# A change to a kernel

A Trainium2 kernel in Tile. Each change is traced through the code before it is run; then its result is given, and at the end why.

## The reference

~~~python
import numpy as np
import jax
import jax.numpy as jnp
def _softmax(x, axis=-1):
    return jax.nn.softmax(x, axis=axis)
def _gelu(x):
    return jax.nn.gelu(x, approximate=True)
def _silu(x):
    return jax.nn.silu(x)
def _sigmoid(x):
    return jax.nn.sigmoid(x)
def _layernorm(x, axis=-1, eps=1e-5):
    m = jnp.mean(x, axis=axis, keepdims=True)
    v = jnp.var(x, axis=axis, keepdims=True)
    return (x - m) / jnp.sqrt(v + eps)
def _scatter_add(tgt, idx, src, axis=0):
    return tgt.at[idx].add(src)
def _segment_sum(src, seg, n):
    return jax.ops.segment_sum(src, seg, n)
kernel_name = 'mk_adj_preln_d2_adj_256_8bd7a6'
def setup_inputs(seed: int = 0):
    np.random.seed(seed)
    _w = jnp.asarray
    def _rec_inputs():
        import jax
        import jax.numpy as jnp
        _gk = jax.random.key(seed)
        x = -0.0002928 + 1 * jax.random.normal(jax.random.fold_in(_gk, 1), (16, 1024, 256), jnp.float32)
        _a = jax.random.bernoulli(jax.random.fold_in(_gk, 2), 0.00390625, (1024, 1024))
        _a = jnp.logical_or(_a, jnp.swapaxes(_a, -1, -2))
        _a = jnp.logical_or(_a, jnp.eye(1024, dtype=bool))
        _af = _a.astype(jnp.float32)
        _af = _af * jax.random.uniform(jax.random.fold_in(_gk, 3), (1024, 1024), jnp.float32, 0.05, 5.06092)
        adj = _af
        return x, adj
    x, adj = _rec_inputs()
    def _L0_gnn_setup():
        import jax, jax.numpy as jnp
        import numpy as np
        HEADS = 4
        key = jax.random.key(seed)
        k1, k2, k3 = jax.random.split(key, 3)
        B, N, C = (16, 1024, 256)
        x = jax.random.normal(k1, (B, N, C), dtype=jnp.float32)
        para = jnp.ones((1, C, 32, 32), dtype=jnp.float32)
        adj = jax.random.normal(k2, (N, N), dtype=jnp.float32)
        kv_w = jax.random.normal(k3, (C, 2 * C), dtype=jnp.float32) * 0.02
        return {'x': x, 'para': para, 'adj': adj, 'kv_w': kv_w}
    _L0_gnn_all = _L0_gnn_setup()
    _L0_gnn_in = {k: v for k, v in _L0_gnn_all.items() if k in ('para', 'kv_w', )}
    del _L0_gnn_all
    def _L1_gnn_setup():
        import jax, jax.numpy as jnp
        import numpy as np
        EPS = 1e-05
        def _batchnorm(x, gamma, beta):
            mu = jnp.mean(x, axis=0)
            var = jnp.var(x, axis=0)
            return (x - mu) * jax.lax.rsqrt(var + EPS) * gamma + beta
        key = jax.random.key(seed)
        ks = jax.random.split(key, 4)
        b, n, d, h, o = (32, 2048, 256, 512, 256)
        features = jax.random.normal(ks[0], (b, n, d), dtype=jnp.float32)
        A = jax.random.uniform(ks[1], (n, n), dtype=jnp.float32)
        lim1 = float(np.sqrt(6.0 / (d + h)))
        W1 = jax.random.uniform(ks[2], (h, d), minval=-lim1, maxval=lim1, dtype=jnp.float32)
        b1 = jnp.zeros((h,), jnp.float32)
        lim2 = float(np.sqrt(6.0 / (h + o)))
        W2 = jax.random.uniform(ks[3], (o, h), minval=-lim2, maxval=lim2, dtype=jnp.float32)
        b2 = jnp.zeros((o,), jnp.float32)
        g1 = jnp.ones((h,), jnp.float32)
        be1 = jnp.zeros((h,), jnp.float32)
        g2 = jnp.ones((o,), jnp.float32)
        be2 = jnp.zeros((o,), jnp.float32)
        return {'features': features, 'A': A, 'W1': W1, 'b1': b1, 'g1': g1, 'be1': be1, 'W2': W2, 'b2': b2, 'g2': g2, 'be2': be2}
    _L1_gnn_all = _L1_gnn_setup()
    _L1_gnn_in = {k: v for k, v in _L1_gnn_all.items() if k in ('W1', 'b1', 'g1', 'be1', 'W2', 'b2', 'g2', 'be2', )}
    del _L1_gnn_all
    return {
        "x": x,
        "adj": adj,
        "L0_gnn_para": _L0_gnn_in["para"],
        "L0_gnn_kv_w": _L0_gnn_in["kv_w"],
        "L1_gnn_W1": _L1_gnn_in["W1"],
        "L1_gnn_b1": _L1_gnn_in["b1"],
        "L1_gnn_g1": _L1_gnn_in["g1"],
        "L1_gnn_be1": _L1_gnn_in["be1"],
        "L1_gnn_W2": _L1_gnn_in["W2"],
        "L1_gnn_b2": _L1_gnn_in["b2"],
        "L1_gnn_g2": _L1_gnn_in["g2"],
        "L1_gnn_be2": _L1_gnn_in["be2"],
    }
def reference(x, adj, L0_gnn_para, L0_gnn_kv_w, L1_gnn_W1, L1_gnn_b1, L1_gnn_g1, L1_gnn_be1, L1_gnn_W2, L1_gnn_b2, L1_gnn_g2, L1_gnn_be2):
    import jax
    import jax.numpy as jnp
    def _L0_gnn_ref(x, para, adj, kv_w):
        import jax, jax.numpy as jnp
        import numpy as np
        HEADS = 4
        B, N, C = x.shape
        h = HEADS
        hd = C // h
        fea = jnp.transpose(x, (0, 2, 1))
        c_adj = jnp.mean(fea, axis=1)
        diff = c_adj[:, None, :] - c_adj[:, :, None]
        A = jnp.abs(jnp.abs(jax.nn.sigmoid(diff) - 0.5) - 0.5) * 2.0
        A_s = (A + jnp.transpose(A, (0, 2, 1))) * 0.5
        Wg = adj[None, :, :] * A_s
        g = jnp.einsum('bcn,bnm->bcm', fea, Wg)
        g = jax.nn.relu(g * para.reshape(1, C, N))
        q = jnp.transpose(g, (0, 2, 1)).reshape(B, N, h, hd).transpose(0, 2, 1, 3)
        kv = (x @ kv_w).reshape(B, N, 2, h, hd).transpose(2, 0, 3, 1, 4)
        k, v = (kv[0], kv[1])
        scale = (1.0 + 1e-06) / (np.sqrt(hd) + 1e-06)
        attn = jax.nn.softmax(jnp.einsum('bhnd,bhmd->bhnm', q, k) * scale, axis=-1)
        out = jnp.einsum('bhnm,bhmd->bhnd', attn, v)
        return out.transpose(0, 2, 1, 3).reshape(B, N, C)
    def _L1_gnn_ref(features, A, W1, b1, g1, be1, W2, b2, g2, be2):
        import jax, jax.numpy as jnp
        import numpy as np
        EPS = 1e-05
        def _batchnorm(x, gamma, beta):
            mu = jnp.mean(x, axis=0)
            var = jnp.var(x, axis=0)
            return (x - mu) * jax.lax.rsqrt(var + EPS) * gamma + beta
        b, n, d = features.shape
        A_norm = A + jnp.eye(n, dtype=A.dtype)
        deg = jnp.sum(A_norm, axis=0) + jnp.sum(A_norm, axis=1) - jnp.diagonal(A_norm)
        dinv = jax.lax.rsqrt(deg)
        A_hat = A_norm * dinv[:, None] * dinv[None, :]
        agg = jnp.einsum('nm,bmd->bnd', A_hat, features)
        x = agg.reshape(-1, d)
        h = jax.nn.relu(_batchnorm(x @ W1.T + b1, g1, be1))
        out = h @ W2.T + b2
        out = _batchnorm(out, g2, be2)
        return out.reshape(b, n, -1)
    h = jnp.maximum(_layernorm(x, axis=-1), 0.0)
    x = x + _L0_gnn_ref(h, L0_gnn_para, adj, L0_gnn_kv_w)
    h = jnp.maximum(_layernorm(x, axis=-1), 0.0)
    x = x + _L1_gnn_ref(h, adj, L1_gnn_W1, L1_gnn_b1, L1_gnn_g1, L1_gnn_be1, L1_gnn_W2, L1_gnn_b2, L1_gnn_g2, L1_gnn_be2)
    return x
~~~

## The kernel

This version passes the check below. Parts that the changes do not touch are left out, as marked.

~~~python
import math
from contextlib import ExitStack
import concourse.bass as bass
import concourse.tile as tile
from concourse import mybir
from concourse._compat import with_exitstack
from concourse.masks import make_identity
F32 = mybir.dt.float32
AF = mybir.ActivationFunctionType
ALU = mybir.AluOpType
AX = mybir.AxisListType
PSUM = bass.MemoryType.PSUM
DRAM = bass.MemoryType.DRAM
P = 128
HEADS = 4
EPS = 1e-5
@with_exitstack
def gnn_two_layers_kernel(
    ctx: ExitStack,
    tc: tile.TileContext,
    x: bass.AP,
    adj: bass.AP,
    adj_t: bass.AP,
    para: bass.AP,
    kv_w: bass.AP,
    w1_t: bass.AP,
    w2_t: bass.AP,
    vecs: bass.AP,
    out: bass.AP,
):
    nc = tc.nc
    B, N, C = x.shape
    H1 = w1_t.shape[1]
    NT = N // P
    CC = C // P
    HC = H1 // P
    HD = C // HEADS
    FB = 512
# ... lines 39 to 44 stand in the diff
    ident = const.tile([P, P], F32, name="ident")
    make_identity(nc, ident)
    neg_half = const.tile([P, NT], F32, name="neg_half")
    nc.gpsimd.memset(neg_half, -0.5)
    vec = const.tile([P, 18], F32, name="vec")
    nc.sync.dma_start(out=vec, in_=vecs)
    b1, g1, be1 = (vec[:, i * HC : (i + 1) * HC] for i in range(3))
    b2, g2, be2 = (vec[:, 3 * HC + i * CC : 3 * HC + (i + 1) * CC] for i in range(3))
    stats1 = const.tile([P, HC, B * NH, 6], F32, name="stats1")
# ... lines 54 to 120 stand in the diff
            rstd, shift, tmp = (sm[:, i, :] for i in range(3))
            for t in range(NT):
                nc.vector.bn_stats(st6[:, t, :], src[:, t, :])
                nc.vector.bn_aggr(mv[:, t, :], st6[:, t, :])
            rsqrt(rstd, mv[:, :, 1], EPS, tmp)
# ... lines 126 to 134 stand in the diff
                    src[:, t, :],
# ... lines 136 to 202 stand in the diff
                            kvw[:, k, j * P : (j + 1) * P],
                            ht[:, k, g * FB : (g + 1) * FB],
                            start=(k == 0),
# ... lines 206 to 215 stand in the diff
                        nc.tensor.matmul(
                            pv[:, j, :],
                            ht[:, k, t * P : (t + 1) * P],
                            kvw[:, k, C : 2 * C],
# ... lines 220 to 291 stand in the diff
                            h[:, t, k * P : (k + 1) * P],
                            aht[:, t, g * FB : (g + 1) * FB],
# ... lines 294 to 309 stand in the diff
                    y = p2.tile([P, FB], F32, tag="y", name=f"y_{i}_{j}")
# ... lines 311 to 347 stand in the diff
        io = st.enter_context(tc.tile_pool(name="io", bufs=3))
        ps = st.enter_context(tc.tile_pool(name="ps", bufs=4, space=PSUM))
        def affine(stats, gamma, beta, n, name):
            mv = wp.tile([P, n, 2], F32, name=f"mv_{name}")
            sm = wp.tile([P, 4, n], F32, name=f"sm_{name}")
            for j in range(n):
                nc.vector.bn_aggr(mv[:, j, :], stats[:, j].rearrange("p a s -> p (a s)"))
            s, sh, rstd, tmp = (sm[:, i, :] for i in range(4))
            rsqrt(rstd, mv[:, :, 1], EPS, tmp)
            nc.vector.tensor_mul(s, rstd, gamma)
            nc.vector.tensor_mul(sh, mv[:, :, 0], s)
            nc.vector.tensor_sub(sh, beta, sh)
            return s, sh
        w2 = wp.tile([P, HC, C], F32, name="w2")
        nc.sync.dma_start(out=w2, in_=w2_t.rearrange("(k p) c -> p k c", p=P))
        s1, sh1 = affine(stats1, g1, be1, HC, "1")
        y2 = [yp.tile([P, CC, N], F32, name=f"y2_{b}") for b in range(B)]
        for i in range(B * NH):
            b, g = divmod(i, NH)
            y = io.tile([P, HC, FB], F32, tag="yin", name=f"yin_{i}")
            nc.sync.dma_start(out=y, in_=y1_d[i])
            for j in range(HC):
                nc.scalar.activation(
                    y[:, j, :], y[:, j, :], AF.Relu, bias=sh1[:, j : j + 1], scale=s1[:, j : j + 1]
                )
            for k in range(CC):
                pz = ps.tile([P, FB], F32, tag="pz", name=f"pz_{i}_{k}")
                for j in range(HC):
                    nc.tensor.matmul(
                        pz,
                        w2[:, j, k * P : (k + 1) * P],
                        y[:, j, :],
                        start=(j == 0),
                        stop=(j == HC - 1),
                    )
                dst = y2[b][:, k, g * FB : (g + 1) * FB]
                nc.vector.tensor_scalar_add(dst, pz, b2[:, k : k + 1])
                nc.vector.bn_stats(stats2[:, k, i, :], dst)
        s2, sh2 = affine(stats2, g2, be2, CC, "2")
        for b in range(B):
            xo = io.tile([P, NT, C], F32, tag="xo", name=f"xo_{b}")
            nc.sync.dma_start(out=xo, in_=x1_d[b])
            for k in range(CC):
                nc.scalar.activation(
                    y2[b][:, k, :],
                    y2[b][:, k, :],
                    AF.Identity,
                    bias=sh2[:, k : k + 1],
                    scale=s2[:, k : k + 1],
                )
            for g in range(NT // 2):
                pt = ps.tile([P, 2, C], F32, tag="pz", name=f"pt_{b}_{g}")
                for j in range(2):
                    t = 2 * g + j
                    for k in range(CC):
                        nc.tensor.transpose(
                            pt[:, j, k * P : (k + 1) * P], y2[b][:, k, t * P : (t + 1) * P], ident
                        )
                dst = xo[:, 2 * g : 2 * g + 2, :]
                nc.vector.tensor_add(dst, pt, dst)
            nc.gpsimd.dma_start(out=out[b].rearrange("(t p) c -> p t c", p=P), in_=xo)
def kernel(**inputs):
    import numpy as _np
    import concourse.bacc as _bacc
    from concourse.bass_utils import run_bass_kernel_spmd as _run
    a = {k: _np.asarray(v) for k, v in inputs.items()}
    B, N, C = a["x"].shape
    def columns(v):
        return v.reshape(-1, P).T
    arrays = {
        "x": a["x"],
        "adj": a["adj"],
        "adj_t": a["adj"].T,
        "para": a["L0_gnn_para"].reshape(C, N),
        "kv_w": a["L0_gnn_kv_w"],
        "w1_t": a["L1_gnn_W1"].T,
        "w2_t": a["L1_gnn_W2"].T,
        "vecs": _np.concatenate(
            [columns(a["L1_gnn_" + n]) for n in ("b1", "g1", "be1", "b2", "g2", "be2")], axis=1
        ),
# ... lines 428 to 430 left out
    args = [
        nc.dram_tensor(k, v.shape, mybir.dt.from_np(v.dtype), kind="ExternalInput").ap()
        for k, v in arrays.items()
    ]
    args.append(nc.dram_tensor("out_0_dram", (B, N, C), F32, kind="ExternalOutput").ap())
# ... lines 436 to 439 left out
~~~

## The check

Each version is built for the chip and then run in the instruction-level simulator with its race detector on. The run must end, and the outputs must be finite and agree with the reference within bounds. A version can fail by a data race, a semaphore race, a deadlock, NaN or inf, wrong values, a read of memory that it has not written, or a refusal by the build. The simulator fills memory that was never written with NaN and refuses most reads of bytes that still belong to an earlier tile. Tile gives a tile its slot at its first write; tiles of one tag take their slots in the order in which the code first writes them, while other ready work may be reordered; a deadlock over slots is found when the kernel is built.

## Change 1, to the kernel above

~~~diff
--- before.py
+++ after.py
@@ -39,6 +39,8 @@
     NH = N // FB
     QW = 256
     NQ = N // QW
+    TH = NT // 2
+    NG = NT // 2
     SCALE = (1.0 + 1e-06) / (math.sqrt(HD) + 1e-06)
     const = ctx.enter_context(tc.tile_pool(name="const", bufs=1))
     dram = ctx.enter_context(tc.tile_pool(name="dram", bufs=1, space=DRAM))
@@ -54,67 +56,92 @@
     stats2 = const.tile([P, CC, B * NH, 6], F32, name="stats2")
     x1_d = [dram.tile([P, NT, C], F32, name=f"x1_d{b}") for b in range(B)]
     y1_d = [dram.tile([P, HC, FB], F32, name=f"y1_d{i}") for i in range(B * NH)]
+    UNITS = B * CC * NH
+    seen = const.tile([P, 2, UNITS], F32, name="seen")
+    ones = const.tile([P, HD], F32, name="ones")
+    nc.gpsimd.memset(ones, 1.0)
     def rsqrt(dst, src, add, tmp):
         nc.gpsimd.tensor_scalar_add(tmp, src, add)
         nc.gpsimd.tensor_tensor(dst, tmp, neg_half[:, : dst.shape[1]], op=ALU.pow)
-    with ExitStack() as st:
-        big = st.enter_context(tc.tile_pool(name="big", bufs=1))
-        p1 = st.enter_context(tc.tile_pool(name="p1", bufs=1))
-        p2 = st.enter_context(tc.tile_pool(name="p2", bufs=2))
-        p3 = st.enter_context(tc.tile_pool(name="p3", bufs=3))
-        ps_sc = st.enter_context(tc.tile_pool(name="ps_sc", bufs=2, space=PSUM))
-        ps_tp = st.enter_context(tc.tile_pool(name="ps_tp", bufs=2, space=PSUM))
-        ps_mm = st.enter_context(tc.tile_pool(name="ps_mm", bufs=2, space=PSUM))
-        xs, hs, qs, ks, vs = {}, {}, {}, {}, {}
+    def layers(shifted):
+        kind = "s" if shifted else "f"
+        st = ExitStack()
+        big = st.enter_context(tc.tile_pool(name=f"big_{kind}", bufs=1))
+        p1 = st.enter_context(tc.tile_pool(name=f"p1_{kind}", bufs=1))
+        p2 = st.enter_context(tc.tile_pool(name=f"p2_{kind}", bufs=2))
+        p3 = st.enter_context(tc.tile_pool(name=f"p3_{kind}", bufs=3))
+        p4 = st.enter_context(tc.tile_pool(name=f"p4_{kind}", bufs=4))
+        p5 = st.enter_context(tc.tile_pool(name=f"p5_{kind}", bufs=5))
+        ps_sc = st.enter_context(tc.tile_pool(name=f"ps_sc_{kind}", bufs=2, space=PSUM))
+        ps_o = st.enter_context(tc.tile_pool(name=f"ps_o_{kind}", bufs=1, space=PSUM))
+        ps_mm = st.enter_context(tc.tile_pool(name=f"ps_mm_{kind}", bufs=3, space=PSUM))
+        xs, hs, hts, ats, qs, ks, vs = {}, {}, {}, {}, {}, {}, {}
+        def bank(name):
+            return ps_mm.tile([P, FB], F32, tag="mm", name=name)
         def load_x(b):
-            xs[b] = p2.tile([P, NT, C], F32, tag="x", name=f"x_{b}")
+            xs[b] = p3.tile([P, NT, C], F32, tag="x", name=f"x_{b}")
             nc.sync.dma_start(out=xs[b], in_=x[b].rearrange("(t p) c -> p t c", p=P))
+        def load_adj(q, th, name):
+            t = p3.tile([P, TH, QW], F32, tag="adj", name=name)
+            nc.sync.dma_start(
+                out=t,
+                in_=adj[th * TH * P : (th + 1) * TH * P, q * QW : (q + 1) * QW].rearrange(
+                    "(t p) m -> p t m", p=P
+                ),
+            )
+            return t
         load_x(0)
-        adj_sb = big.tile([P, NT, N], F32, name="adj_sb")
-        nc.sync.dma_start(out=adj_sb, in_=adj.rearrange("(t p) m -> p t m", p=P))
         kvw = big.tile([P, CC, 2 * C], F32, name="kvw")
         nc.sync.dma_start(out=kvw, in_=kv_w.rearrange("(k p) j -> p k j", p=P))
         para_sb = big.tile([P, CC, N], F32, name="para_sb")
         nc.sync.dma_start(out=para_sb, in_=para.rearrange("(k p) n -> p k n", p=P))
+        w1 = big.tile([P, CC, H1], F32, name="w1")
         aht = big.tile([P, NT, N], F32, name="aht")
-        nc.sync.dma_start(out=aht, in_=adj_t.rearrange("(t p) n -> p t n", p=P))
-        w1 = big.tile([P, CC, H1], F32, name="w1")
-        nc.sync.dma_start(out=w1, in_=w1_t.rearrange("(k p) j -> p k j", p=P))
+        rows = big.tile([P, NQ, NT], F32, name="rows")
         def broadcast_row(dst, col, name):
             for g in range(NT // 4):
                 cb = p1.tile([P, 4, P], F32, tag="cb", name=f"cb_{name}_{g}")
                 nc.vector.tensor_copy(
                     cb, col[:, 4 * g : 4 * g + 4].unsqueeze(2).to_broadcast([P, 4, P])
                 )
-                pt = ps_tp.tile([P, FB], F32, tag="tp", name=f"cbp_{name}_{g}")
+                pt = bank(f"cbp_{name}_{g}")
                 for j in range(4):
                     nc.tensor.transpose(pt[:, j * P : (j + 1) * P], cb[:, j, :], ident)
                 nc.scalar.copy(dst[:, g * FB : (g + 1) * FB], pt)
-                yield
+                yield 0.5
         def graph():
+            nc.sync.dma_start(out=w1, in_=w1_t.rearrange("(k p) j -> p k j", p=P))
+            for t in range(NT):
+                nc.sync.dma_start(
+                    out=aht[:, t, :], in_=adj_t.rearrange("(t p) n -> p t n", p=P)[:, t, :]
+                )
             sm = big.tile([P, 6, NT], F32, name="deg")
             row, diag, col, deg, tmp, dinv = (sm[:, i, :] for i in range(6))
-            nc.vector.tensor_reduce(row, adj_sb, AX.X, ALU.add)
+            nc.vector.tensor_reduce(row, rows.rearrange("p q t -> p t q"), AX.X, ALU.add)
+            yield 0.5
             for t in range(NT):
                 blk = aht[:, t, t * P : (t + 1) * P]
                 nc.vector.tensor_add(blk, blk, ident)
                 db = p1.tile([P, P], F32, tag="cb", name=f"db_{t}")
                 nc.vector.tensor_mul(db, blk, ident)
                 nc.vector.tensor_reduce(diag[:, t : t + 1], db, AX.X, ALU.add)
-            yield
-            nc.vector.tensor_reduce(col, aht, AX.X, ALU.add)
+                nc.vector.tensor_reduce(col[:, t : t + 1], aht[:, t, :], AX.X, ALU.add)
+                yield 1.0
             nc.vector.tensor_add(deg, col, row)
             nc.vector.tensor_sub(deg, deg, diag)
             rsqrt(dinv, deg, 1.0, tmp)
-            yield
+            yield 2.0
             dbc = p1.tile([P, N], F32, tag="cbc", name="dbc")
             yield from broadcast_row(dbc, dinv, "deg")
             for t in range(NT):
                 nc.vector.scalar_tensor_tensor(
                     aht[:, t, :], aht[:, t, :], dinv[:, t : t + 1], dbc, op0=ALU.mult, op1=ALU.mult
                 )
-            yield
-        def norm_relu(src, tag, b, acc=None):
+                yield 1.0
+        csums = {}
+        def norm_relu(b, first):
+            tag = "a" if first else "b"
+            src = xs[b]
             st6 = p2.tile([P, NT, 6], F32, tag="st6", name=f"st6_{tag}_{b}")
             mv = p2.tile([P, NT, 2], F32, tag="mv", name=f"mv_{tag}_{b}")
             sm = p2.tile([P, 3, NT], F32, tag="lnsm", name=f"lnsm_{tag}_{b}")
@@ -126,9 +153,10 @@
             nc.vector.scalar_tensor_tensor(
                 shift, mv[:, :, 0], -1.0, rstd, op0=ALU.mult, op1=ALU.mult
             )
-            yield
+            if first:
+                csums[b] = p2.tile([P, NT], F32, tag="csum", name=f"csum_{b}")
             h = p1.tile([P, NT, C], F32, tag="h", name=f"h_{tag}_{b}")
-            hs[b] = h
+            hs[tag, b] = h
             for t in range(NT):
                 nc.scalar.activation(
                     h[:, t, :],
@@ -136,67 +164,69 @@
                     AF.Relu,
                     bias=shift[:, t : t + 1],
                     scale=rstd[:, t : t + 1],
-                    accum_out=None if acc is None else acc[:, t : t + 1],
+                    accum_out=csums[b][:, t : t + 1] if first else None,
                 )
-            yield
-        def pre(b):
-            csum = p2.tile([P, NT], F32, tag="csum", name=f"csum_{b}")
-            yield from norm_relu(xs[b], "a", b, csum)
-            h = hs[b]
+            yield 0.0
+        def queries(b):
+            h, csum = hs["a", b], csums[b]
             cbc = p1.tile([P, N], F32, tag="cbc", name=f"cbc_{b}")
             yield from broadcast_row(cbc, csum, f"c{b}")
-            def weights(q):
-                w = p2.tile([P, NT, QW], F32, tag="w", name=f"w_{b}_{q}")
-                for t in range(NT):
+            def weights(q, th):
+                a = load_adj(q, th, f"adj_{b}_{q}_{th}")
+                w = p3.tile([P, TH, QW], F32, tag="w", name=f"w_{b}_{q}_{th}")
+                if b == 0:
+                    nc.vector.tensor_reduce(
+                        rows[:, q, th * TH : (th + 1) * TH], a, AX.X, ALU.add
+                    )
+                for t in range(TH):
                     nc.scalar.activation(
                         w[:, t, :],
                         cbc[:, q * QW : (q + 1) * QW],
                         AF.Abs,
-                        bias=csum[:, t : t + 1],
+                        bias=csum[:, th * TH + t : th * TH + t + 1],
                         scale=-1.0,
                     )
                 nc.scalar.activation(w, w, AF.Tanh, scale=-0.5 / C)
-                nc.vector.scalar_tensor_tensor(
-                    w, w, 1.0, adj_sb[:, :, q * QW : (q + 1) * QW], op0=ALU.add, op1=ALU.mult
-                )
+                nc.vector.scalar_tensor_tensor(w, w, 1.0, a, op0=ALU.add, op1=ALU.mult)
                 return w
-            w_next = weights(0)
-            yield
+            ws = [weights(0, 0), weights(0, 1)]
             ht = p1.tile([P, CC, N], F32, tag="ht", name=f"ht_{b}")
+            hts[b] = ht
             for k in range(CC):
                 for g in range(NH):
-                    pt = ps_tp.tile([P, FB], F32, tag="tp", name=f"htp_{b}_{k}_{g}")
+                    pt = bank(f"htp_{b}_{k}_{g}")
                     for j in range(FB // P):
                         t = g * (FB // P) + j
                         nc.tensor.transpose(
                             pt[:, j * P : (j + 1) * P], h[:, t, k * P : (k + 1) * P], ident
                         )
                     nc.scalar.copy(ht[:, k, g * FB : (g + 1) * FB], pt)
-                    yield
-            qs[b] = [p3.tile([P, N], F32, tag="q", name=f"q_{b}_{k}") for k in range(CC)]
+                    yield 0.5
+            qs[b] = [p4.tile([P, N], F32, tag="q", name=f"q_{b}_{k}") for k in range(CC)]
             for q in range(NQ):
-                w = w_next
-                if q + 1 < NQ:
-                    w_next = weights(q + 1)
-                yield
+                now, ws = ws, []
                 for k in range(CC):
-                    pg = ps_mm.tile([P, FB], F32, tag="mm", name=f"pg_{b}_{q}_{k}")
+                    pg = bank(f"pg_{b}_{q}_{k}")
                     for t in range(NT):
                         nc.tensor.matmul(
                             pg[:, :QW],
                             h[:, t, k * P : (k + 1) * P],
-                            w[:, t, :],
+                            now[t // TH][:, t % TH, :],
                             start=(t == 0),
                             stop=(t == NT - 1),
                         )
                     dst = qs[b][k][:, q * QW : (q + 1) * QW]
                     nc.vector.tensor_mul(dst, pg[:, :QW], para_sb[:, k, q * QW : (q + 1) * QW])
                     nc.scalar.activation(dst, dst, AF.Relu, scale=SCALE)
-                    yield
+                    if q + 1 < NQ:
+                        ws.append(weights(q + 1, k))
+                    yield 3.5
+        def keys_values(b):
+            ht = hts[b]
             ks[b] = [p3.tile([P, N], F32, tag="k", name=f"k_{b}_{k}") for k in range(CC)]
             for j in range(CC):
                 for g in range(NH):
-                    pk = ps_mm.tile([P, FB], F32, tag="mm", name=f"pk_{b}_{j}_{g}")
+                    pk = bank(f"pk_{b}_{j}_{g}")
                     for k in range(CC):
                         nc.tensor.matmul(
                             pk,
@@ -206,10 +236,10 @@
                             stop=(k == CC - 1),
                         )
                     nc.scalar.copy(ks[b][j][:, g * FB : (g + 1) * FB], pk)
-                    yield
-            vs[b] = p2.tile([P, NT, C], F32, tag="v", name=f"v_{b}")
+                    yield 1.75
+            vs[b] = [p3.tile([P, NT, P], F32, tag="v", name=f"v_{b}_{k}") for k in range(CC)]
             for g in range(NT // 2):
-                pv = ps_mm.tile([P, 2, C], F32, tag="mm", name=f"pv_{b}_{g}")
+                pv = bank(f"pv_{b}_{g}").rearrange("p (j c) -> p j c", j=2)
                 for j in range(2):
                     t = 2 * g + j
                     for k in range(CC):
@@ -220,72 +250,18 @@
                             start=(k == 0),
                             stop=(k == CC - 1),
                         )
-                nc.vector.tensor_copy(vs[b][:, 2 * g : 2 * g + 2, :], pv)
-                yield
-        def scores(b, k, t):
-            sc = [
-                ps_sc.tile([P, N], F32, tag="sc", name=f"sc_{b}_{k}_{t}_{e}") for e in range(2)
-            ]
+                for k in range(CC):
+                    nc.vector.tensor_copy(
+                        vs[b][k][:, 2 * g : 2 * g + 2, :], pv[:, :, k * P : (k + 1) * P]
+                    )
+                yield 1.75
+        def aggregate(b):
+            h = hs["b", b]
+            at = p1.tile([P, NH, CC, FB], F32, tag="ht", name=f"at_{b}")
+            ats[b] = at
             for g in range(NH):
-                for e in range(2):
-                    r0 = e * HD
-                    nc.tensor.matmul(
-                        sc[e][:, g * FB : (g + 1) * FB],
-                        qs[b][k][r0 : r0 + HD, t * P : (t + 1) * P],
-                        ks[b][k][r0 : r0 + HD, g * FB : (g + 1) * FB],
-                        start=True,
-                        stop=True,
-                    )
-            made = []
-            for e in range(2):
-                sm = p3.tile([P, 3], F32, tag="smx", name=f"smx_{b}_{k}_{t}_{e}")
-                nc.vector.tensor_reduce(sm[:, 0:1], sc[e], AX.X, ALU.max, negate=True)
-                pr = p3.tile([P, N], F32, tag="p", name=f"p_{b}_{k}_{t}_{e}")
-                nc.scalar.activation(
-                    pr, sc[e], AF.Exp, bias=sm[:, 0:1], accum_out=sm[:, 1:2]
-                )
-                nc.vector.reciprocal(sm[:, 2:3], sm[:, 1:2])
-                made.append((pr, sm))
-            return made
-        def attend(b, hd, t, pr, sm):
-            pts = []
-            for g in range(NH):
-                tp = ps_tp.tile([P, FB], F32, tag="tp", name=f"tp_{b}_{hd}_{t}_{g}")
-                for j in range(FB // P):
-                    m = g * (FB // P) + j
-                    nc.tensor.transpose(
-                        tp[:, j * P : (j + 1) * P], pr[:, m * P : (m + 1) * P], ident
-                    )
-                pt = p3.tile([P, FB], F32, tag="pt", name=f"pt_{b}_{hd}_{t}_{g}")
-                if g % 2 == 0:
-                    nc.scalar.copy(pt, tp)
-                else:
-                    nc.vector.tensor_copy(pt, tp)
-                pts.append(pt)
-            po = ps_mm.tile([P, FB], F32, tag="mm", name=f"po_{b}_{hd}_{t}")
-            for m in range(NT):
-                g, j = divmod(m, FB // P)
-                nc.tensor.matmul(
-                    po[:, :HD],
-                    pts[g][:, j * P : (j + 1) * P],
-                    vs[b][:, m, hd * HD : (hd + 1) * HD],
-                    start=(m == 0),
-                    stop=(m == NT - 1),
-                )
-            dst = xs[b][:, t, hd * HD : (hd + 1) * HD]
-            nc.vector.scalar_tensor_tensor(
-                dst, po[:, :HD], sm[:, 2:3], dst, op0=ALU.mult, op1=ALU.add
-            )
-        def post(b, after_norm=None):
-            nc.gpsimd.dma_start(out=x1_d[b], in_=xs[b])
-            yield from norm_relu(xs[b], "b", b)
-            h = hs[b]
-            if after_norm is not None:
-                after_norm()
-            for g in range(NH):
-                at = p1.tile([P, CC, FB], F32, tag="at", name=f"at_{b}_{g}")
                 for k in range(CC):
-                    pa = ps_mm.tile([P, FB], F32, tag="mm", name=f"pa_{b}_{g}_{k}")
+                    pa = bank(f"pa_{b}_{g}_{k}")
                     for t in range(NT):
                         nc.tensor.matmul(
                             pa,
@@ -294,16 +270,21 @@
                             start=(t == 0),
                             stop=(t == NT - 1),
                         )
-                    nc.vector.tensor_copy(at[:, k, :], pa)
-                    yield
+                        if t % 4 == 3 and t + 1 < NT:
+                            yield 3.45
+                    nc.vector.tensor_copy(at[:, g, k, :], pa)
+                    yield 3.45
+        def hidden(b):
+            at = ats[b]
+            for g in range(NH):
                 i = b * NH + g
                 for j in range(HC):
-                    py = ps_mm.tile([P, FB], F32, tag="mm", name=f"py_{i}_{j}")
+                    py = bank(f"py_{i}_{j}")
                     for k in range(CC):
                         nc.tensor.matmul(
                             py,
                             w1[:, k, j * P : (j + 1) * P],
-                            at[:, k, :],
+                            at[:, g, k, :],
                             start=(k == 0),
                             stop=(k == CC - 1),
                         )
@@ -311,37 +292,220 @@
                     nc.scalar.activation(y, py, AF.Identity, bias=b1[:, j : j + 1])
                     nc.vector.bn_stats(stats1[:, j, i, :], y)
                     nc.gpsimd.dma_start(out=y1_d[i][:, j, :], in_=y)
-                    yield
+                    yield 1.75
+        def normed(b):
+            nc.gpsimd.dma_start(out=x1_d[b], in_=xs[b])
+            yield from norm_relu(b, False)
+        def load_and_norm(b):
+            load_x(b)
+            yield 0.0
+            yield from norm_relu(b, True)
         def background(b):
             if b == 0:
-                load_x(1)
                 yield from graph()
+            if b + 1 < B:
+                yield from queries(b + 1)
+            if b > 0:
+                yield from normed(b - 1)
+            if b + 1 < B:
+                yield from keys_values(b + 1)
+            if b > 0:
+                yield from aggregate(b - 1)
+            if b + 2 < B:
+                yield from load_and_norm(b + 2)
+            if b > 0:
+                yield from hidden(b - 1)
+        def run(*parts):
+            for part in parts:
+                for _ in part:
+                    pass
+        def shifted_attention(b):
+            for hd in range(HEADS):
+                k, e = divmod(hd, 2)
+                r = slice(e * HD, (e + 1) * HD)
+                for t in range(NT):
+                    name = f"{b}_{hd}_{t}"
+                    sc = ps_sc.tile([P, N], F32, tag="sc", name=f"sc_{name}")
+                    for g in range(NH):
+                        nc.tensor.matmul(
+                            sc[:, g * FB : (g + 1) * FB],
+                            qs[b][k][r, t * P : (t + 1) * P],
+                            ks[b][k][r, g * FB : (g + 1) * FB],
+                            start=True,
+                            stop=True,
+                        )
+                    sm = p2.tile([P, 3], F32, tag="smx", name=f"smx_{name}")
+                    nc.vector.tensor_reduce(sm[:, 0:1], sc, AX.X, ALU.max, negate=True)
+                    pr = p5.tile([P, N], F32, tag="p", name=f"p_{name}")
+                    nc.scalar.activation(
+                        pr, sc, AF.Exp, bias=sm[:, 0:1], accum_out=sm[:, 1:2]
+                    )
+                    nc.vector.reciprocal(sm[:, 2:3], sm[:, 1:2])
+                    pt = p5.tile([P, N], F32, tag="p", name=f"pt_{name}")
+                    for g in range(NH):
+                        tp = bank(f"tp_{name}_{g}")
+                        for j in range(FB // P):
+                            m = g * (FB // P) + j
+                            nc.tensor.transpose(
+                                tp[:, j * P : (j + 1) * P], pr[:, m * P : (m + 1) * P], ident
+                            )
+                        nc.scalar.copy(pt[:, g * FB : (g + 1) * FB], tp)
+                    po = bank(f"po_{name}")
+                    for m in range(NT):
+                        nc.tensor.matmul(
+                            po[:, :HD],
+                            pt[:, m * P : (m + 1) * P],
+                            vs[b][k][:, m, r],
+                            start=(m == 0),
+                            stop=(m == NT - 1),
+                        )
+                    dst = xs[b][:, t, hd * HD : (hd + 1) * HD]
+                    nc.vector.scalar_tensor_tensor(
+                        dst, po[:, :HD], sm[:, 2:3], dst, op0=ALU.mult, op1=ALU.add
+                    )
+        def scores(b, k, f, g):
+            made = []
+            for m in (2 * g, 2 * g + 1):
+                sc = ps_sc.tile([P, 2, FB], F32, tag="sc", name=f"sc_{b}_{k}_{f}_{m}")
+                for e in range(2):
+                    r = slice(e * HD, (e + 1) * HD)
+                    nc.tensor.matmul(
+                        sc[:, e, :],
+                        ks[b][k][r, m * P : (m + 1) * P],
+                        qs[b][k][r, f * FB : (f + 1) * FB],
+                        start=True,
+                        stop=True,
+                    )
+                pr = p5.tile([P, 2, FB], F32, tag="p", name=f"p_{b}_{k}_{f}_{m}")
+                nc.scalar.activation(pr, sc, AF.Exp)
+                made.append(pr)
+            return made
+        class Unit:
+            def __init__(self, b, k, f):
+                self.at = (b, k, f)
+                self.name = f"{b}_{k}_{f}"
+                self.acc = None
+            def add(self, pr):
+                if self.acc is None:
+                    self.acc = p1.tile([P, 2, FB], F32, tag="acc", name=f"acc_{self.name}")
+                    self.held = pr
+                elif self.held is not None:
+                    nc.vector.tensor_add(self.acc, self.held, pr)
+                    self.held = None
+                else:
+                    nc.vector.tensor_add(self.acc, self.acc, pr)
+            def values(self, g, prs):
+                b, k, f = self.at
+                if g == 0:
+                    self.o = ps_o.tile([P, FB], F32, tag="o", name=f"o_{self.name}")
+                for i, pr in enumerate(prs):
+                    m = 2 * g + i
+                    for e in range(2):
+                        r = slice(e * HD, (e + 1) * HD)
+                        nc.tensor.matmul(
+                            self.o[r, :],
+                            vs[b][k][:, m, r],
+                            pr[:, e, :],
+                            start=(m == 0),
+                            stop=(m == NT - 1),
+                        )
+                if g == NG - 1:
+                    self.os = p1.tile([P, FB], F32, tag="os", name=f"os_{self.name}")
+                    nc.scalar.copy(self.os, self.o)
+            def divide(self):
+                b, k, f = self.at
+                sums = bank(f"sums_{self.name}")
+                for e in range(2):
+                    r = slice(e * HD, (e + 1) * HD)
+                    nc.tensor.matmul(
+                        sums[r, :], ones, self.acc[:, e, :], start=True, stop=True
+                    )
+                inv = p1.tile([P, FB], F32, tag="inv", name=f"inv_{self.name}")
+                nc.vector.reciprocal(inv, sums)
+                nc.vector.tensor_mul(self.os, self.os, inv)
+                u = (b * CC + k) * NH + f
+                nc.vector.tensor_reduce(seen[:, 0, u : u + 1], inv, AX.X, ALU.max)
+                nc.vector.tensor_reduce(seen[:, 1, u : u + 1], inv, AX.X, ALU.min)
+            def finish(self):
+                b, k, f = self.at
+                pt = bank(f"ot_{self.name}")
+                for j in range(FB // P):
+                    nc.tensor.transpose(
+                        pt[:, j * P : (j + 1) * P], self.os[:, j * P : (j + 1) * P], ident
+                    )
+                dst = xs[b][:, f * (FB // P) : (f + 1) * (FB // P), k * P : (k + 1) * P]
+                nc.vector.tensor_add(dst, pt.rearrange("p (j c) -> p j c", c=P), dst)
+        def attention(first_step):
+            units = [Unit(b, k, f) for b in range(B) for k in range(CC) for f in range(NH)]
+            steps = [(u, g) for u in units for g in range(NG)]
+            per_graph = CC * NH * NG
+            before = None
+            bg, done = iter(()), 0.0
+            for s in range(len(steps) + 1):
+                ended = None
+                if before is not None:
+                    (unit, g), prs = before
+                    unit.values(g, prs)
+                    if g == NG - 1:
+                        unit.divide()
+                        ended = unit
+                if s == len(steps):
+                    ended.finish()
+                    break
+                unit, g = steps[s]
+                b = unit.at[0]
+                if s % per_graph == 0:
+                    run(bg)
+                    bg, done = background(b), 0.0
+                    total = (27.0 + 14.0 + 3.0) * (b + 1 < B) + (27.6 + 14.0) * (b > 0)
+                    total += 22.0 * (b == 0)
+                prs = scores(*unit.at, g)
+                due = total * (s % per_graph + 1) / per_graph
+                adds = list(prs)
+                while done < due:
+                    cost = next(bg, None)
+                    if adds:
+                        unit.add(adds.pop(0))
+                    if cost is None:
+                        break
+                    done += cost
+                for pr in adds:
+                    unit.add(pr)
+                if ended is not None:
+                    ended.finish()
+                before = (steps[s], prs)
+            run(bg)
+        with st:
+            if shifted:
+                for b in range(B):
+                    if b == 0:
+                        run(norm_relu(0, True), queries(0), graph(), keys_values(0))
+                    else:
+                        run(load_and_norm(b), queries(b), keys_values(b))
+                    shifted_attention(b)
+                    run(normed(b), aggregate(b), hidden(b))
             else:
-                more = b + 1 < B
-                yield from post(b - 1, (lambda: load_x(b + 1)) if more else None)
-            if b + 1 < B:
-                yield from pre(b + 1)
-        for _ in pre(0):
-            pass
-        units = [(b, k, t) for b in range(B) for k in range(CC) for t in range(NT)]
-        per_graph = CC * NT
-        PIECES = 46
-        made = scores(*units[0])
-        bg = iter(())
-        for i, (b, k, t) in enumerate(units):
-            u = i % per_graph
-            if u == 0:
-                bg = background(b)
-            for _ in range((u + 1) * PIECES // per_graph - u * PIECES // per_graph):
-                next(bg, None)
-            if u == per_graph - 1:
-                for _ in bg:
-                    pass
-            attend(b, 2 * k, t, *made[0])
-            attend(b, 2 * k + 1, t, *made[1])
-            made = scores(*units[i + 1]) if i + 1 < len(units) else None
-        for _ in post(B - 1):
-            pass
+                with tc.manual_schedule(engines={mybir.EngineType.PE}):
+                    run(norm_relu(0, True), queries(0), keys_values(0), load_and_norm(1))
+                    attention(0)
+                    run(normed(B - 1), aggregate(B - 1), hidden(B - 1))
+    layers(False)
+    with ExitStack() as st:
+        fp = st.enter_context(tc.tile_pool(name="fp", bufs=1))
+        fps = st.enter_context(tc.tile_pool(name="fps", bufs=1, space=PSUM))
+        ext = fp.tile([P, 4], F32, name="ext")
+        nc.vector.tensor_reduce(ext[:, 0:1], seen[:, 0, :], AX.X, ALU.max)
+        nc.vector.tensor_reduce(ext[:, 1:2], seen[:, 1, :], AX.X, ALU.min)
+        nc.vector.tensor_scalar(ext[:, 0:1], ext[:, 0:1], 1e25, None, op0=ALU.is_le)
+        nc.vector.tensor_scalar(ext[:, 1:2], ext[:, 1:2], 1e-30, None, op0=ALU.is_ge)
+        nc.vector.tensor_mul(ext[:, 2:3], ext[:, 0:1], ext[:, 1:2])
+        good = fps.tile([P, 1], F32, name="good")
+        nc.tensor.matmul(good[0:1, :], ext[:, 2:3], ones[:, 0:1], start=True, stop=True)
+        bad = fp.tile([1, 1], mybir.dt.int32, name="bad")
+        nc.vector.tensor_scalar(bad, good[0:1, :], -1.0, float(P), op0=ALU.mult, op1=ALU.add)
+        again = nc.values_load(bad[0:1, 0:1], min_val=0, max_val=P)
+    with tc.If(again > 0):
+        layers(True)
     with ExitStack() as st:
         wp = st.enter_context(tc.tile_pool(name="wp", bufs=1))
         yp = st.enter_context(tc.tile_pool(name="yp", bufs=1))
~~~

### Trace

1. Hunks in order.
- Constants `TH = NG = 4`.
- New const tiles `seen` [P,2,64] and `ones` [P,64].
- The first phase becomes `layers(shifted)`: pools p1 to p5, `ps_sc` 2, `ps_o` 1, `ps_mm` 3.
- adj streamed in [P,4,256] pieces (tag `adj`); row sums go to `rows`; the `graph` loads move.
- `norm_relu`, `queries`, `keys_values`, `aggregate`, `hidden` are generators with costs. `vs[b]` is split into two tiles.
- `shifted_attention` keeps the old softmax; `scores`/`Unit` compute transposed scores, exp without a max, and sums by a ones matmul.
- `attention` interleaves these with PE in manual order.
- After it: a range test on `seen`, `values_load`, and `tc.If(again > 0)` around `layers(True)`.

2. SBUF bytes per partition.
- const: 512+32+72+3072+1536+512+256 = 5992.
- big: 4096+8192+4096+32768+128+192 = 49472.
- p1: cb 2048, cbc 4096, h 8192, ht 8192, acc 4096, os 2048, inv 2048 = 30720.
- p2: about 2×2450 = 4900.
- p3: 3×(8192+4096×4) = 73728.
- p4: 16384. p5: 20480.
- Total about 201700, against about 208 KiB. It fits with some 11 KB over.

PSUM: 2×2 + 1 + 3 = 8 banks, exactly the chip's 8. `fps` opens after `with st` has closed. The second `layers` opens after `fps` closes.

3. Values of the graph degree. `rows[:, q, th*4:(th+1)*4]` is written for all q in 0..3, th in 0..1 in `queries(0)`, because `weights(q + 1, k)` uses k = 0, 1 as th. `graph()` runs afterwards in both modes. `col` now includes the identity, as does `diag`; `row` does not, and `rsqrt(dinv, deg, 1.0, tmp)` adds it. This equals the reference degree.

4. Attention math. `scores` forms [key, query]: lhsT `ks[b][k][r, m*P:...]` (64×128), rhs `qs[...]` (64×512), same start partition. e = 0 and e = 1 are different row tiles; do they meet in one bank? `sc[:, e, :]` is 2 KiB each, so each has its own bank. `values` writes `self.o[r, :]`, partitions 0–63 and 64–127, with `start=(m == 0)`. The PSUM page of the Trainium skill says `first_mm` clears bits only in the bank's written quadrants, so the e = 1 start leaves e = 0's group intact. `divide` sums `acc` over keys into both halves, so `inv` lines up with `os` rows. `finish` transposes back and adds to `xs[b][:, 4f:4f+4, k*P:...]`, the right rows and channels. `add` covers m0 (held), m0+m1, then each later pr: all eight are included.

5. Exp range. q is about 9 neighbours × 2.5 × 0.4 / 8, near 1.2; k has deviation near 0.23; over 64 channels the scores have deviation of a few units. exp stays far from 3e38, and 1/sum stays between 1e-30 and 1e25. Then `ext[:, 2:3]` is 1 everywhere, `good` = 128, `bad` = 0, and the branch is not taken. All 64 columns of `seen` are written: u runs (b*2+k)*2+f over 0..63. `good[0:1, :]` is the only part of `good` read.

6. Slots, tag `k`, three for two per graph. Can the write of `ks[b+1][1]` wait on a read that PE reaches only later? Middle graph: total = 44 + 41.6 = 85.6, or 5.35 a step. `queries` costs 1 + 2 + 28 = 31. Step 5 (due 32.1) ends at 32.75 with key piece j0g0. Step 6 (due 37.45) runs j0g1, j1g0, j1g1, to 38.0. `ks[b+1][1]` thus needs the slot of `ks[b][0]`, whose last read is `scores` at step 7. PE holds two `mm` banks (pk j1g0, j1g1). Before that read it has `values` (bank `o`) and `scores` (tag `sc`), neither of which needs an `mm` bank. The exps feeding them are other ready work on ScalarE and may go before the waiting copies. The read happens and the slot frees. No cycle.

7. Tag `v`, three for two. Step 7 is due 42.8: pieces pv0 39.75, pv1 41.5, pv2 43.25, then stop. The copy into `vs[b+1][1]` needs `vs[b][0]`, last read by `values` at the start of step 8. Three pv tiles hold exactly the three `mm` banks. The next PE work is `unit.values(g, prs)` with g = 3, which needs only the `o` bank it already owns. That frees `vs[b][0]`, the DVE copies drain, and only then does `divide` ask for a bank. A fourth pv piece in step 7 would have closed a cycle; pv3 falls in step 8, after `values`. It closes with no bank to spare.

8. Graph 0: total 66, 4.125 a step. `graph` costs 19.5 and `queries(1)` 31, so keys start at 50.5, in step 12, with k = 0 long finished. Graph 14 has the middle total. Graph 15 runs only aggregate and hidden of 14.

9. Single-slot tags. `h`: h_a(b+1) is read by `queries(b+1)`, then h_b(b-1) by `aggregate(b-1)`, then h_a(b+2): background order matches. `ht`: ht(b+1) is read through `keys_values`, then `at` is written, and `hidden` reads it before the next graph because of `run(bg)`. `cbc`: dbc's readers precede cbc_1. `acc`: sums are read before the new unit's first add. `os`, `inv`: finished within the step. `o`: the copy to `os` comes before the next first write.

10. Multi-slot tags. `w`: two in `now`, the third written after k = 0; the fourth waits on the k = 1 matmuls, already issued. `q`: four slots hold b and b+1. `x`: b-1, b, b+1, with b+2 loaded after `normed(b-1)` and `aggregate(b-1)`. `p`: two old plus two new against five. `csum`: one live.

11. Is `xs[b-1]` complete before `normed(b-1)`? Its last `finish` is at the end of step 0 of graph b, where only 5.35 of cost has been issued, and `normed` comes after 31. In graph 15 `normed` is the first piece of background: due at step 0 is 2.6, and `while done < due` runs `normed(14)` inside step 0. That comes before `ended.finish()` for unit (14, 1, 1), which is called after the loop.

12. Following that. For b = 15 `background` skips `queries` and `keys_values`, since `b + 1 < B` is false. At s = 240: `values` and `divide` for the last unit of graph 14, then `run(bg)`, then `background(15)`, `scores`, and the while loop with done = 0 < 2.6. The first `next(bg)` executes `nc.gpsimd.dma_start(out=x1_d[b], in_=xs[b])` for b = 14, and all of `norm_relu(14, False)`, yielding 0.0. Only after the loop does `ended.finish()` add to `xs[14][:, 4:8, 128:256]`. Tile orders accesses by program order, so the store and the norm read xs[14] without that unit's attention output. No later line rewrites `x1_d[14]`. Rows 512–1023, channels 128–255 of graph 14 lack their attention term.

13. Size of the error. The missing term is an attention-weighted mean of v, whose entries have deviation 0.23 around a per-channel mean of about 0.02×0.4×16 = 0.13. So an eighth of a percent of the whole tensor (a quarter of one graph in sixteen, 1.6%) is off by 0.1 to 0.2 in the residual, plus a disturbed layer norm and aggregate for graph 14. Outputs are of size 1 to 2. The 1.6% figure is the right fraction. Whether the bounds see it depends on their form: an elementwise bound does, a loose global norm may not (relative norm error near 0.15×0.125/1.5, about 1%).

14. Remaining. `shifted_attention` is never executed, and its tags rotate in code order. The tail phases are unchanged. No late-write race arises, since Tile orders `finish` after the DMA read.

15. Weighing. Slots and banks close, the tightest at step 7 of a middle graph by `values` needing no `mm` bank. The certain fault on every schedule is at s = 240: the store and norm of graph 14 precede its last `finish`. It yields finite wrong values; the one doubt is whether the check's bounds are tight enough to see it.

Verdict before the run: it gives wrong values (chance of passing: 30 in 100).

### Result

The version gave wrong values.

~~~text
output 0 (16, 1024, 256): relative error 2.921e-02 (under 2e-2 is asked for); farthest at (14, 773, 240): -0.817354142665863 for 0.2676917016506195
~~~

## Trying a fix

Steps 11 and 12 found it: the farthest element (14, 773, 240) lies in graph 14, rows 512 to 1023, channels 128 to 255, the block that `ended.finish()` adds after `normed(14)`. The relative error 2.921e-02 exceeds 2e-2. `finish` must come before the new background's first piece.

~~~diff
--- before.py
+++ after.py
@@ -457,4 +457,7 @@
                 if s % per_graph == 0:
                     run(bg)
+                    if ended is not None:
+                        ended.finish()
+                        ended = None
                     bg, done = background(b), 0.0
                     total = (27.0 + 14.0 + 3.0) * (b + 1 < B) + (27.6 + 14.0) * (b > 0)
~~~

At every graph boundary the last unit now adds its block to `xs` before `background(b)` starts, so the store and norm of graph 14 read finished rows. `ended = None` prevents a second add. On PE the transposes move ahead of `scores` and of the first aggregate matmul; their `mm` bank is freed by a VectorE add that waits on nothing later. Tile space is unchanged. A second, smaller value fault hidden by this one is the remaining risk. Chance of passing: 90 in 100.

The patched version passed the check.

The pass confirms that the early `ended.finish()` removes the wrong values; the patched version was not run on a chip. It cures the order rather than quieting the check. It also puts the transposes before `scores` at the boundaries into graphs 1 to 14, where nothing needed that. Another place, not run, is `background`: in graph 15, a piece costing more than 2.6 before `normed(b - 1)`.

## Why change 1 failed

Tile orders accesses to `xs[b]` as the code issues them, so a reader issued before the last add reads without it, and no race shows. For graphs 1 to 14, `queries(b + 1)`, with cost 31, stands before `normed(b - 1)` and keeps it out of step 0. A chip would compute the same wrong values, since every dependency is honoured as written; not run.

The trace in hindsight. The forecast was right. Step 12 decided it.

Step 8, "Graph 15 runs only aggregate and hidden of 14": it also runs `normed(14)`, first, as step 11 says.

Step 11, "only 5.35 of cost has been issued": 5.35 is what is due. The loop passes it with its first piece of 3.5, after six of 0.5, so 6.5 is issued, still far below 31.

Step 13, "an eighth of a percent of the whole tensor": 1/64 is 1.56%. "off by 0.1 to 0.2": the farthest element of the output, the second layer's part included, is off by 1.085; the message does not give the residual's own share. "about 1%": the run gave 2.921%, over the 2% bound, which settles the doubt about tolerance.

Step 12, "No later line rewrites `x1_d[14]`", holds only while `layers(True)` does not run: its `normed(b)` stores every `x1_d[b]` again, after the whole attention. Step 5, and step 14's "never executed", rest on estimated score sizes, but the wrong block at graph 14 bears them out, since `layers(True)` would have overwritten it. The patched version was built and ran to its end, so the slot arguments of steps 6 and 7 met no contradiction.

To carry over. When a software pipeline defers a unit's last update past a block of background work, check in every outer iteration that no reader of that update is issued before it. Look hardest at the final iterations, where skipped stages no longer delay the reader.
